# A change to a kernel

A Trainium2 kernel in raw Bass. Each change is traced through the code before it is run; then its result is given, and at the end why.

## The inputs

The reference program's inputs, by name, type and shape:

~~~text
L0_attn_x: float32 [4, 512, 256]
L0_attn_B: float32 [128, 256]
L0_attn_C: float32 [256, 128]
L0_attn_D: float32 [256]
L0_ffn_gate_w: float32 [8, 256]
L0_ffn_w1: float32 [8, 512, 256]
L0_ffn_w2: float32 [8, 256, 512]
L0_ffn_w3: float32 [8, 512, 256]
L0_c: float32 [4, 256]
L0_wmod: float32 [256, 1536]
~~~

## The kernel

This version passes the check below. Parts that the changes do not touch are left out, as marked.

~~~python
from contextlib import ExitStack
import concourse.bass as bass
from concourse import mybir
P = 128
BATCH, SEQ, D, NSTATE = 4, 512, 256, 128
E, I, TOPK = 8, 512, 2
TOKENS = BATCH * SEQ
TILES = TOKENS // P
PB = SEQ // P
KD = D // P
KI = I // P
SLOT_TILES = TOKENS * TOPK // P + E - 1
ALWAYS = TOKENS * TOPK // P + E // 2
W3 = KD * I
W2 = 2 * W3
WSTEP = W2 + KI * D
MROW = 3 * D
PIECES = 3
GROUPS = 4
ROWS = 4
EPS = 1e-5
JITTER2 = 0.02
FAR = -3.0e38
# ... lines 24 to 28 left out
ALU = mybir.AluOpType
ACT = mybir.ActivationFunctionType
AX_X = mybir.AxisListType.X
C_ID = 0
C_UP = C_ID + P
C_IOTA = C_UP + P
C_TOK = C_IOTA + P
C_TIE = C_TOK + 2 * TILES
C_TRASH = C_TIE + E
C_BEFORE = C_TRASH + 1
C_END = C_BEFORE + E * E
def build(nc, x_in, bT_in, c_in, dT_in, gw_in, w_in, cond_in, wmod_in, const_in, out):
    ctx = ExitStack()
    with ctx:
        def sb(name, cols, dt=F32):
            return ctx.enter_context(nc.sbuf_tensor(name, [P, cols], dt))
        def sem(name):
            return ctx.enter_context(nc.semaphore(name))
        h2_dram = nc.dram_tensor("h2_gb_rows", (TOKENS, 2 * D), F32, kind="Internal").ap()
        mod_dram = nc.dram_tensor("mod_rows", (BATCH, 3 * D), F32, kind="Internal").ap()
        w = sb("experts", E * WSTEP)
        x = sb("x", TILES * D)
        wmod = sb("wmod", 2 * KD * MROW)
        const = sb("const", C_END)
        bT = sb("bT", KD * NSTATE)
        c_nat = sb("c_nat", KD * NSTATE)
# ... lines 55 to 58 left out
        WC = KD * BATCH
# ... lines 60 to 87 left out
        R = PB * E
        TE = TILES * E
        NP = TOPK * TILES
        logit = sb("logit", 2 * TE)
        logit_abs = sb("logit_abs", TE)
        top = sb("top", NP)
        tie = sb("tie", TE)
        tie_max = sb("tie_max", TILES)
# ... lines 96 to 99 left out
        expo = sb("expo", 2 * TE)
        expo_sum = sb("expo_sum", NP)
        gate = sb("gate", NP)
        both = sb("both", TE, BF16)
        upper_b = sb("upper_b", P, BF16)
        ones_b = sb("ones_b", P, BF16)
        slot_of = sb("slot_of", TE)
        slot_pick = sb("slot_pick", 2 * TE)
        slot = sb("slot", NP)
        slot_i = sb("slot_i", NP, I32)
        lo_i = sb("lo_i", NP, I32)
        hi_i = sb("hi_i", NP, I32)
        lo_h = sb("lo_h", NP, F16)
        lo_hot = attn_w[:, :].bitcast(F16)[:, 0:NP * P]
        cnt_i = sb("cnt_i", E, I32)
        tiles_i = sb("tiles_i", E, I32)
# ... lines 116 to 118 left out
        end_tile = sb("end_tile", E)
        hi_h = sb("hi_h", NP, F16)
        gate_hi = sb("gate_hi", NP, F16)
        gate_lo = sb("gate_lo", NP, F16)
        gate_rest = sb("gate_rest", NP)
        iota_h = sb("iota_h", P, F16)
        past = sb("past", SLOT_TILES * E)
# ... lines 126 to 130 left out
        HV = 3 * SLOT_TILES
        hi_hot = sb("hi_hot", NP * SLOT_TILES, F16)
        hi_val = wmod[:, :].bitcast(F16)[:, 0:NP * HV]
        slot_tab = sb("slot_tab", HV)
        slot_gate = sb("slot_gate", SLOT_TILES)
# ... lines 136 to 147 left out
        actT = rest[:, 2 * D + 2 * I:2 * D + 2 * I + KI * P]
        ident = const[:, C_ID:C_ID + P]
        bank = [ctx.enter_context(nc.psum_tensor(f"bank{n}", [P, 512], F32)) for n in range(8)]
        xhatT_ps = bank[0:2]
# ... lines 152 to 169 left out
        cond_loaded = sem("cond_loaded")
        x_first_loaded = sem("x_batch0_loaded")
        x_second_loaded = sem("x_batch1_loaded")
        x_rest_loaded = sem("x_rest_loaded")
        small_loaded = sem("small_weights_loaded")
        wmod_a_loaded = sem("wmod_a_loaded")
        wmod_b_loaded = sem("wmod_b_loaded")
        warm_set = sem("warm_up_operand_set")
        w_loaded = sem("expert_weights_loaded")
        consts_set = sem("pool_constants_set")
        mod_stored = sem("mod_rows_stored")
        mod_spread = sem("mod_rows_spread")
        cond_done = sem("silu_of_cond_done")
        row_a_ready = sem("mod_rows_a_psum_ready")
        row_b_ready = sem("mod_rows_b_psum_ready")
        row_a_done = sem("mod_rows_a_copied")
        row_b_done = sem("mod_rows_b_copied")
        modrow_done = sem("mod_rows_done")
        col_a_ready = sem("mod_cols_a_psum_ready")
        col_b_ready = sem("mod_cols_b_psum_ready")
        modcol_done = sem("mod_cols_done")
        ga_d_ready = sem("ga_times_D_ready")
        c_scaled_ready = sem("c_scaled_ready")
        c_ga_ps_ready = sem("c_ga_psum_ready")
        c_ga_ready = sem("c_ga_ready")
        diag_ready = sem("diag_ready")
        var_ready = sem("var_eps_ready")
        rstd_ready = sem("rstd_ready")
        var2_ready = sem("var_eps2_ready")
        rstd2_ready = sem("rstd2_ready")
        shift2_ready = sem("shift2_ready")
        xhat_ready = sem("xhat_ready")
        xhatT_ready = sem("xhatT_psum_ready")
        hT_ready = sem("hT_ready")
        state_ps_ready = sem("state_psum_ready")
        state_ready = sem("state_ready")
        attn_ready = sem("attn_psum_ready")
        x1_ready = sem("x1_ready")
        xhat2_ready = sem("xhat2_ready")
        h2_scaled = sem("h2_scaled")
        h2_ready = sem("h2_ready")
        h2T_ps_ready = sem("h2T_psum_ready")
        h2T_ready = sem("h2T_ready")
        logits_ready = sem("logits_psum_ready")
        logits_out = sem("logits_copied")
        h2_stored = [sem("h2_rows_stored_even"), sem("h2_rows_stored_odd")]
        gb_stored = sem("gb_rows_stored")
        x1_stored = sem("x1_stored_to_output")
        both_ready = sem("both_choices_ready")
        dve_done = sem("vector_step_done")
        below_ready = sem("distances_ready")
        expo_ready = sem("exponentials_ready")
        keep_ready = sem("keep_masks_ready")
        sum_step = sem("sums_of_exponentials_step")
        gate_ready = sem("gates_ready")
        gate_hi_ready = sem("gates_high_part_ready")
        gate_rest_ready = sem("gates_rest_ready")
        gate_lo_ready = sem("gates_low_part_ready")
        rank_ready = sem("ranks_psum_ready")
        count_ready = sem("expert_totals_ready")
        lo_hot_ready = sem("slot_in_tile_one_hots_ready")
        tok_vals_ready = sem("token_values_ready")
        table_ps_ready = sem("slot_table_psum_ready")
        from_ready = sem("rows_to_fetch_ready")
        table_ready = sem("slot_tables_ready")
        hots_ready = sem("slot_tile_one_hots_ready")
        gate_vals_ready = sem("gate_values_ready")
        idx_ready = sem("row_indices_copied")
        rows_loaded = [sem(f"rows_gathered{n}") for n in range(ROWS)]
        rowsT_ps_ready = sem("rowsT_psum_ready")
        rowsT_ready = sem("rowsT_ready")
        up1_ready = sem("up1_psum_ready")
        up3_ready = sem("up3_psum_ready")
        silu_ready = sem("silu_ready")
        act_ready = sem("act_ready")
        actT_ps_ready = sem("actT_psum_ready")
        actT_ready = sem("actT_ready")
        y_ready = sem("y_psum_ready")
        y_gated_ready = sem("y_gated_ready")
        y_added = sem("y_added_to_output")
        block = ctx.enter_context(nc.Block())
        UNROLL = 4
        LAST = ALWAYS - 1
        HEAD = 2 + (LAST - 2) % UNROLL
        assert UNROLL == ROWS and (LAST - HEAD) % UNROLL == 0
        MORE = range(ALWAYS, SLOT_TILES)
        def slots_used(engine):
            return engine.value_load(tiles_used[0:1, 0:1], min_val=0, max_val=SLOT_TILES)
        @block.sync
        def _(sp):
            def x_rows(ap, b, n):
                return ap[b * SEQ:(b + n) * SEQ, :].rearrange("(j p) d -> p j d", p=P)
            def tiles(t, b, n):
                return t[:, b * PB * D:(b + n) * PB * D].rearrange("p (j d) -> p j d", d=D)
            def load_piece(n):
                part = WSTEP // PIECES
                sp.dma_start(w[:, bass.ds(n * part, part)], w_in[:, bass.ds(n * part, part)]).then_inc(w_loaded, 16)
            half = KD * MROW
            sp.dma_start(cond[:, :], cond_in).then_inc(cond_loaded, 16)
            sp.dma_start(tiles(x, 0, 1), x_rows(x_in, 0, 1)).then_inc(x_first_loaded, 16)
            sp.dma_start(wmod[:, 0:half], wmod_in[:, 0:half]).then_inc(wmod_a_loaded, 16)
            sp.dma_start(const[:, :], const_in).then_inc(const_loaded, 16)
            sp.dma_start(c_nat[:, :], c_in).then_inc(small_loaded, 16)
            sp.dma_start(bT[:, :], bT_in).then_inc(small_loaded, 16)
            sp.dma_start(dT[:, :], dT_in).then_inc(small_loaded, 16)
            sp.dma_start(gw[:, :], gw_in).then_inc(small_loaded, 16)
            sp.dma_start(wmod[:, half:2 * half], wmod_in[:, half:2 * half]).then_inc(wmod_b_loaded, 16)
            sp.dma_start(tiles(x, 1, 1), x_rows(x_in, 1, 1)).then_inc(x_second_loaded, 16)
            sp.dma_start(tiles(x, 2, 2), x_rows(x_in, 2, 2)).then_inc(x_rest_loaded, 16)
            sp.wait_ge(modrow_done, 1)
            sp.dma_start(mod_dram, mod_row[0:BATCH, MROW:2 * MROW]).then_inc(mod_stored, 16)
            sp.wait_ge(mod_stored, 16)
            sp.dma_start(mod_all[:, :], mod_dram.rearrange("(a b) c -> a (b c)", a=1).to_broadcast((P, BATCH * MROW)))\
                .then_inc(mod_spread, 16)
            sp.wait_ge(mod_spread, 16)
            with sp.Fori(0, BATCH) as b:
                sp.dma_start(h2_dram[bass.ds(b * SEQ, SEQ), D:2 * D].rearrange("(j p) d -> p j d", p=P),
                             mod_all[:, bass.ds(b * MROW + 2 * D, D)].unsqueeze(1).to_broadcast((P, PB, D)))\
                    .then_inc(gb_stored, 16)
            for n in range(PIECES):
                load_piece(n)
            with sp.Fori(0, BATCH // 2) as pair:
                for odd in range(2):
                    b = pair * 2 + odd
                    sp.wait_ge(x1_ready, 2 * b + 2)
# ... lines 295 to 304 left out
        NG = NP // GROUPS
        SUM_STEPS = 4
        assert E == 1 << (SUM_STEPS - 1)
        CHOICE_PARTS = ((0, TILES - PB), (TILES - PB, TILES))
        def by_tile(ap, g):
            return ap[:, g * NG:(g + 1) * NG].unsqueeze(2).to_broadcast((P, NG, SLOT_TILES))
        def tile_hots(g):
            return hi_hot[:, g * NG * SLOT_TILES:(g + 1) * NG * SLOT_TILES].rearrange("p (n s) -> p n s", s=SLOT_TILES)
        def tile_values(g, m):
            vals = hi_val[:, g * NG * HV:(g + 1) * NG * HV].rearrange("p (n v) -> p n v", v=HV)
            return vals[:, :, m * SLOT_TILES:(m + 1) * SLOT_TILES]
        @block.gpsimd
        def _(pool):
# ... lines 318 to 321 left out
            def power1(b):
                pool.wait_ge(var_ready, b + 1)
                pool.tensor_tensor(rstd[:, :], var_eps[:, :], minus_half[:, :], ALU.pow).then_inc(rstd_ready, 1)
            def power2(b):
                pool.wait_ge(var2_ready, b + 1)
                if b:
                    pool.wait_ge(xhat2_ready, PB * b)
                pool.tensor_tensor(rstd2[:, :], var_eps2[:, :], minus_half[:, :], ALU.pow).then_inc(rstd2_ready, 1)
                pool.wait_ge(rstd2_ready, b + 1)
                pool.tensor_tensor(shift2[:, :], minus_mean2[:, :], rstd2[:, :], ALU.mult).then_inc(shift2_ready, 1)
            def row(b, m):
                return mod_all[:, b * MROW + m * D:b * MROW + (m + 1) * D].unsqueeze(1).to_broadcast((P, PB, D))
            def h2_tiles(b):
                return h2[:, (b % 2) * PB * D:(b % 2 + 1) * PB * D].rearrange("p (j d) -> p j d", d=D)
            def scale_h2(b):
                pool.wait_ge(xhat2_ready, PB * (b + 1))
                if b >= 2:
                    pool.wait_ge(h2_stored[b % 2], 16 * (b // 2))
                pool.tensor_tensor(h2_tiles(b), xhat2[b % 2].rearrange("p (j d) -> p j d", d=D), row(b, 1), ALU.mult)\
                    .then_inc(h2_scaled, 1)
            def shift_h2(b):
                pool.wait_ge(h2_scaled, b + 1)
                pool.tensor_tensor(h2_tiles(b), h2_tiles(b), row(b, 0), ALU.add).then_inc(h2_ready, 1)
# ... lines 345 to 361 left out
            pool.wait_ge(keep_ready, 2 * TOPK)
            pool.tensor_tensor(keep[:, :], keep[:, :], expo[:, :], ALU.mult).then_inc(sum_step, 1)
            kept = keep[:, :].rearrange("p (n e) -> p n e", e=E)
            for step in range(1, SUM_STEPS):
# ... lines 366 to 371 left out
            pool.wait_ge(gate_lo_ready, 1)
            for g in range(GROUPS):
                pool.wait_ge(hots_ready, g + 1)
                for m, val in enumerate((gate_hi, gate_lo)):
                    pool.tensor_tensor(tile_values(g, m + 1), tile_hots(g), by_tile(val, g), ALU.mult)\
                        .then_inc(gate_vals_ready, 1)
            copies = pool.alloc_register("index_copies")
            def copy_index(now, table, s, count):
                pool.tensor_copy(now, table[:, bass.ds(s, 1)]).then_inc(idx_ready, 1)
                if count is None:
                    pool.reg_add(copies, copies, 1)
                    count = copies
                pool.wait_ge(gb_stored, 16 * BATCH)
                pool.wait_ge(idx_ready, count)
            def fetch(s, h, count=None):
                copy_index(from_now[:, h:h + 1], row_from, s, count)
                pool.indirect_dma_start(rows[h], None, h2_dram,
                                        bass.IndirectOffsetOnAxis(ap=from_now[:, h:h + 1], axis=0))\
                    .then_inc(rows_loaded[h], 16)
            def add_back(s, count=None):
                pool.wait_ge(y_gated_ready, s + 1)
                copy_index(to_now[:, :], row_to, s, count)
                pool.indirect_dma_start(out, bass.IndirectOffsetOnAxis(ap=to_now[:, :], axis=0), y_gated,
                                        None, compute_op=ALU.add).then_inc(y_added, 16)
# ... lines 396 to 438 left out
        def _(act):
            act.wait_ge(cond_loaded, 16)
            act.activation(cond_silu[:, :], cond[:, :], ACT.Silu).then_inc(cond_done, 1)
            def modulate(b):
                for k in range(KD):
                    act.wait_ge(xhatT_ready, KD * b + k + 1)
                    act.activation(hT[:, k * SEQ:(k + 1) * SEQ], xhatT_ps[k][:, :], ACT.Identity,
                                   bias=mod_col[:, k * BATCH + b:k * BATCH + b + 1],
                                   scale=mod_col[:, WC + k * BATCH + b:WC + k * BATCH + b + 1]).then_inc(hT_ready, 1)
            def state(b):
                act.wait_ge(state_ps_ready, b + 1)
                act.activation(stateT[:, :], state_ps[:, :], ACT.Tanh).then_inc(state_ready, 1)
            def normalize2(b):
                act.wait_ge(shift2_ready, b + 1)
                if b >= 2:
                    act.wait_ge(h2_scaled, b - 1)
                    act.wait_ge(h2T_ps_ready, b - 1)
                for q in range(PB):
                    act.activation(xhat2[b % 2][:, q * D:(q + 1) * D], x[:, (b * PB + q) * D:(b * PB + q + 1) * D], ACT.Identity,
                                   bias=shift2[:, q:q + 1], scale=rstd2[:, q:q + 1]).then_inc(xhat2_ready, 1)
            def modulate2(b):
                for k in range(KD):
                    act.wait_ge(h2T_ps_ready, b + 1)
                    act.activation(h2T[:, k * SEQ:(k + 1) * SEQ], h2T_ps[k][:, :], ACT.Identity,
                                   bias=mod_col[:, 3 * WC + k * BATCH + b:3 * WC + k * BATCH + b + 1],
                                   scale=mod_col[:, 4 * WC + k * BATCH + b:4 * WC + k * BATCH + b + 1]).then_inc(h2T_ready, 1)
            act.wait_ge(row_a_ready, 1)
            act.activation(mod_row[0:BATCH, 2 * D:3 * D], row_a_ps[1][0:BATCH, 0:D], ACT.Copy).then_inc(row_a_done, 1)
            act.wait_ge(modcol_done, 1)
            modulate(0)
            def diagonals(b):
                for k in range(KD):
                    last = act.activation(diag[:, b * D + k * P:b * D + (k + 1) * P], ident, ACT.Copy,
                                          scale=ga_d[:, k * BATCH + b:k * BATCH + b + 1])
                last.then_inc(diag_ready, 1)
            def copy_c_ga(n):
                act.wait_ge(c_ga_ps_ready, n + 1)
                act.activation(c_ga[:, n * 512:(n + 1) * 512], c_ga_ps[n][:, :], ACT.Copy).then_inc(c_ga_ready, 1)
            act.wait_ge(const_loaded, 16)
            act.wait_ge(ga_d_ready, 1)
            diagonals(0)
            copy_c_ga(0)
            state(0)
            copy_c_ga(1)
            for b in range(1, BATCH):
                diagonals(b)
            for b in range(BATCH):
                if b + 1 < BATCH:
                    act.wait_ge(attn_ready, 2 * (b + 1))
                    modulate(b + 1)
                    state(b + 1)
                if b == 1:
                    act.wait_ge(modcol_done, 2)
                if b >= 2:
                    act.wait_ge(logits_ready, b - 1)
                if b >= 1:
                    modulate2(b - 1)
                normalize2(b)
            act.wait_ge(logits_ready, BATCH - 1)
            modulate2(BATCH - 1)
            for n, (j0, j1) in enumerate(CHOICE_PARTS):
                for c in range(TOPK):
                    cols = slice(c * TE + j0 * E, c * TE + j1 * E)
                    act.wait_ge(below_ready, TOPK * n + c + 1)
                    act.activation(expo[:, cols], below[:, cols], ACT.Exp, scale=-1.0).then_inc(expo_ready, 1)
            act.wait_ge(gate_ready, 1)
            act.activation(gate_hi[:, :], gate[:, :], ACT.Copy).then_inc(gate_hi_ready, 1)
            act.wait_ge(gate_rest_ready, 1)
            act.activation(gate_lo[:, :], gate_rest[:, :], ACT.Copy, scale=2048.0).then_inc(gate_lo_ready, 1)
            for g in range(GROUPS):
                act.wait_ge(hots_ready, g + 1)
                for n in range(NG):
                    act.activation(tile_values(g, 0)[:, n, :], tile_hots(g)[:, n, :], ACT.Copy,
                                   scale=const[:, C_TOK + g * NG + n:C_TOK + g * NG + n + 1]).then_inc(tok_vals_ready, 1)
            act.activation(cond_silu[:, :], cond[:, :], ACT.Silu)
            def copy_rowsT(s):
                act.wait_ge(rowsT_ps_ready, s + 1)
                act.activation(rowsT, rowsT_ps[:, 0:KD * P], ACT.Copy).then_inc(rowsT_ready, 1)
            act.wait_ge(table_ready, 1)
            used = slots_used(act)
            copy_rowsT(0)
            def tile(s, more=True):
                act.wait_ge(up1_ready, s + 1)
                act.activation(silu, up1_ps[:, :], ACT.Silu).then_inc(silu_ready, 1)
                if more:
                    copy_rowsT(s + 1)
                act.wait_ge(actT_ps_ready, s + 1)
                act.activation(actT, actT_ps[:, :], ACT.Copy).then_inc(actT_ready, 1)
            for s in range(HEAD):
                tile(s)
            with act.Fori(0, (LAST - HEAD) // UNROLL) as r:
                s0 = r * UNROLL + HEAD
                for u in range(UNROLL):
                    tile(s0 + u)
            tile(LAST, False)
            with act.If(used > ALWAYS):
                copy_rowsT(ALWAYS)
                for s in MORE:
                    tile(s, s + 1 < SLOT_TILES)
        @block.tensor
        def _(pe):
            def transpose_xhat(b):
                pe.wait_ge(xhat_ready, b + 1)
                for k in range(KD):
                    for q in range(PB):
                        last = pe.transpose(xhatT_ps[k][:, q * P:(q + 1) * P],
                                            xhat[:, q * D + k * P:q * D + (k + 1) * P], ident)
                    last.then_inc(xhatT_ready, 1)
            def mod_rows(ps, half):
                for n, (col, width) in enumerate(((0, 512), (512, 256))):
                    for k in range(KD):
                        c0 = (half * KD + k) * MROW + col
                        last = pe.matmul(ps[n][0:BATCH, 0:width], cond_silu[:, k * BATCH:(k + 1) * BATCH],
                                         wmod[:, c0:c0 + width], start=(k == 0), stop=(k == KD - 1))
                return last
            def mod_columns(ps, ms):
                for n, m in enumerate(ms):
                    for c in range(KD):
                        last = pe.matmul(ps[:, n * WC + c * BATCH:n * WC + (c + 1) * BATCH],
                                         mod_row[0:BATCH, m * D + c * P:m * D + (c + 1) * P], ident[0:BATCH, 0:BATCH],
                                         start=True, stop=True)
                return last
            def keep_warm(n):
                for _ in range(n):
                    pe.matmul(warm_ps[:, :], warm_in[:, 0:P], warm_in[:, :], start=True, stop=True)
            def state_in(b):
                for k in range(KD):
                    pe.wait_ge(hT_ready, KD * b + k + 1)
                    last = pe.matmul(state_ps[:, :], bT[:, k * NSTATE:(k + 1) * NSTATE], hT[:, k * SEQ:(k + 1) * SEQ],
                                     start=(k == 0), stop=(k == KD - 1))
                last.then_inc(state_ps_ready, 1)
            def attn(b):
# ... lines 571 to 583 left out
            def transpose_xhat2(b):
                for q in range(PB):
                    pe.wait_ge(xhat2_ready, PB * b + q + 1)
                    for k in range(KD):
                        last = pe.transpose(h2T_ps[k][:, q * P:(q + 1) * P],
                                            xhat2[b % 2][:, q * D + k * P:q * D + (k + 1) * P], ident)
                last.then_inc(h2T_ps_ready, 1)
            def logits(b):
                pe.wait_ge(h2T_ready, KD * (b + 1))
                for q in range(PB):
                    for k in range(KD):
                        last = pe.matmul(logit_ps[:, q * E:(q + 1) * E],
                                         h2T[:, k * SEQ + q * P:k * SEQ + (q + 1) * P], gw[:, k * E:(k + 1) * E],
                                         start=(k == 0), stop=(k == KD - 1))
                last.then_inc(logits_ready, 1)
# ... lines 599 to 603 left out
            pe.wait_ge(const_loaded, 16)
            transpose_xhat(0)
            pe.wait_ge(row_a_done, 2)
            mod_columns(col_a_ps, (0, 1, 2)).then_inc(col_a_ready, 1)
            pe.wait_ge(wmod_b_loaded, 16)
            mod_rows(row_b_ps, 1).then_inc(row_b_ready, 1)
            def transpose_c(n):
                pe.wait_ge(hT_ready, n + 1)
                pe.wait_ge(c_scaled_ready, n + 1)
                for i in range(4):
                    last = pe.transpose(c_ga_ps[n][:, i * P:(i + 1) * P], c_scaled[:, (4 * n + i) * P:(4 * n + i + 1) * P],
                                        ident)
                last.then_inc(c_ga_ps_ready, 1)
            transpose_c(0)
            pe.wait_ge(small_loaded, 64)
            state_in(0)
            transpose_c(1)
            for b in range(BATCH):
                if b >= 1:
                    pe.wait_ge(x1_ready, 2 * b)
                attn(b)
                if b == 0:
                    pe.wait_ge(c_ga_ready, 2)
                if b + 1 < BATCH:
                    transpose_xhat(b + 1)
                if b == 0:
                    pe.wait_ge(row_b_done, 2)
                    pe.wait_ge(modcol_done, 1)
                    mod_columns(col_b_ps, (3, 4)).then_inc(col_b_ready, 1)
                if b >= 2:
                    pe.wait_ge(h2T_ready, KD * (b - 1))
                if b >= 1:
                    transpose_xhat2(b - 1)
                if b + 1 < BATCH:
                    state_in(b + 1)
                if b == 2:
                    pe.wait_ge(modcol_done, 2)
                if b >= 3:
                    pe.wait_ge(logits_out, b - 2)
                if b >= 2:
                    logits(b - 2)
            keep_warm(6)
            pe.wait_ge(logits_out, BATCH - 2)
            logits(BATCH - 2)
            transpose_xhat2(BATCH - 1)
            keep_warm(5)
            pe.wait_ge(logits_out, BATCH - 1)
            logits(BATCH - 1)
            keep_warm(10)
            pe.wait_ge(both_ready, 2)
            for j in range(TILES):
                last = pe.matmul(count_ps, ones_b[:, :], both[:, j * E:(j + 1) * E],
                                 start=(j == 0), stop=(j == TILES - 1))
            last.then_inc(count_ready, 1)
            pe.matmul(rank_ps, upper_b[:, :], both[:, :], start=True, stop=False)
            for d in range(1, TILES):
                last = pe.matmul(rank_ps[:, d * E:TE], ones_b[:, :], both[:, 0:TE - d * E],
                                 start=False, stop=(d == TILES - 1))
            last.then_inc(rank_ready, 1)
            keep_warm(28)
            for g in range(GROUPS):
                pe.wait_ge(lo_hot_ready, g + 1)
                pe.wait_ge(tok_vals_ready, NG * (g + 1))
                pe.wait_ge(gate_vals_ready, 2 * (g + 1))
                for n in range(g * NG, (g + 1) * NG):
                    last = pe.matmul(tab_ps[:, 0:HV], lo_hot[:, n * P:(n + 1) * P], hi_val[:, n * HV:(n + 1) * HV],
                                     start=(n == 0), stop=(n == NP - 1))
                if g == GROUPS - 2:
                    keep_warm(3)
            last.then_inc(table_ps_ready, 1)
            keep_warm(19)
            def transpose_rows(s, h, count):
                pe.wait_ge(rows_loaded[h], count)
                for k in range(KD):
                    last = pe.transpose(rowsT_ps[:, k * P:(k + 1) * P], rows[h][:, k * P:(k + 1) * P], ident)
                last.then_inc(rowsT_ps_ready, 1)
            def weights_needed(s):
                return pe.value_load(load_need[0:1, bass.ds(s, 1)], min_val=16 * PIECES, max_val=16 * PIECES * E)
            def up(s, off, need):
                pe.wait_ge(rowsT_ready, s + 1)
                pe.wait_ge(w_loaded, need)
                for m, ps, done in ((0, up1_ps, up1_ready), (W3, up3_ps, up3_ready)):
                    for k in range(KD):
                        last = pe.matmul(ps[:, :], rowsT[:, k * P:(k + 1) * P], w[:, bass.ds(off + m + k * I, I)],
                                         start=(k == 0), stop=(k == KD - 1))
                    last.then_inc(done, 1)
            def down(s, off):
                pe.wait_ge(actT_ready, s + 1)
                for k in range(KI):
                    last = pe.matmul(y_ps[:, 0:D], actT[:, k * P:(k + 1) * P], w[:, bass.ds(off + W2 + k * D, D)],
                                     start=(k == 0), stop=(k == KI - 1))
                last.then_inc(y_ready, 1)
            def transpose_act(s):
                pe.wait_ge(act_ready, s + 1)
                for k in range(KI):
                    last = pe.transpose(actT_ps[:, k * P:(k + 1) * P], act_[:, k * P:(k + 1) * P], ident)
                last.then_inc(actT_ps_ready, 1)
            def weight_column(s):
                return pe.value_load(expert_off[0:1, bass.ds(s, 1)], min_val=0, max_val=(E - 1) * WSTEP)
            pe.wait_ge(table_ready, 1)
            first_off, first_need = weight_column(0), weights_needed(0)
            transpose_rows(0, 0, 16)
            up(0, first_off, first_need)
            def step(s, h, count, off, with_down=True):
                off = off + [weight_column(s + 1)]
                need = weights_needed(s + 1)
                transpose_rows(s + 1, h, count)
                if with_down:
                    down(s - 1, off[0])
                transpose_act(s)
                up(s + 1, off[2], need)
                return off[1:]
            off = [None, first_off]
            off = step(0, 1, 16, off, False)
            for s in range(1, HEAD):
                if s >= 2:
                    pe.wait_ge(y_gated_ready, s - 1)
                off = step(s, (s + 1) % ROWS, 16 * ((s + 1) // ROWS + 1), off)
            with pe.Fori(0, (LAST - HEAD) // UNROLL) as r:
                s0 = r * UNROLL + HEAD
                off = [weight_column(s0 - 1), weight_column(s0)]
                for u in range(UNROLL):
                    s = s0 + u
                    pe.wait_ge(y_gated_ready, s - 1)
                    off = step(s, (HEAD + u + 1) % ROWS, 16 * (r + (HEAD + u + 1) // ROWS + 1), off)
            def finish(last):
                pe.wait_ge(y_gated_ready, last - 1)
                down(last - 1, weight_column(last - 1))
                transpose_act(last)
                pe.wait_ge(y_gated_ready, last)
                down(last, weight_column(last))
# ... lines 735 to 745 left out
        def _(dve):
            steps = [0]
            def link(ins):
                ins.then_inc(dve_done, 1)
                steps[0] += 1
                dve.wait_ge(dve_done, steps[0])
            def x_tile(b, q):
                return x[:, (b * PB + q) * D:(b * PB + q + 1) * D]
            def moments(st, mv):
                for q in range(PB):
                    last = dve.bn_aggr(mv[:, q * 2:(q + 1) * 2], st[:, q * 6:(q + 1) * 6])
                link(last)
            def statistics(b):
                for q in range(PB):
                    last = dve.bn_stats(stats[:, q * 6:(q + 1) * 6], x_tile(b, q))
                link(last)
                moments(stats, mean_var)
                dve.tensor_scalar(var_eps[:, :], mean_var[:, 1:2 * PB:2], EPS, None, ALU.add).then_inc(var_ready, 1)
            def normalize(b):
                dve.wait_ge(rstd_ready, b + 1)
                if b:
                    dve.wait_ge(xhatT_ready, KD * b)
                for q in range(PB):
                    last = dve.tensor_scalar(xhat[:, q * D:(q + 1) * D], x_tile(b, q),
                                             mean_var[:, 2 * q:2 * q + 1], rstd[:, q:q + 1],
                                             ALU.subtract, ALU.mult)
                last.then_inc(xhat_ready, 1)
            def residual(b):
# ... lines 774 to 782 left out
                if b:
                    dve.wait_ge(shift2_ready, b)
                dve.tensor_scalar(minus_mean2[:, :], mean_var2[:, 0:2 * PB:2], -1.0, None, ALU.mult)
                dve.tensor_scalar(var_eps2[:, :], mean_var2[:, 1:2 * PB:2], EPS, None, ALU.add).then_inc(var2_ready, 1)
            def copy_logits(b):
                dve.wait_ge(logits_ready, b + 1)
                dve.tensor_copy(logit[:, b * R:(b + 1) * R], logit_ps).then_inc(logits_out, 1)
            def clamp_gate(out_, in_, t_sign, t_abs):
                dve.tensor_scalar(t_sign, in_, 0.0, 2.0, ALU.is_ge, ALU.mult)
                link(dve.scalar_tensor_tensor(t_abs, in_, -1.0, in_, ALU.mult, ALU.max))
                link(dve.tensor_scalar(t_abs, t_abs, 0.25, None, ALU.max))
                return dve.scalar_tensor_tensor(out_, t_sign, -1.0, t_abs, ALU.add, ALU.mult)
            dve.wait_ge(x_first_loaded, 16)
            statistics(0)
# ... lines 797 to 801 left out
            dve.wait_ge(const_loaded, 16)
            dve.tensor_copy(upper_b[:, :], const[:, C_UP:C_UP + P])
            dve.tensor_copy(iota_h[:, :], const[:, C_IOTA:C_IOTA + P])
            dve.wait_ge(col_a_ready, 1)
            dve.tensor_copy(mod_col[:, 0:3 * WC], col_a_ps[:, 0:3 * WC]).then_inc(modcol_done, 1)
# ... lines 807 to 810 left out
            dve.tensor_tensor(ga_d[:, :].rearrange("p (k b) -> p k b", b=BATCH),
                              ga.rearrange("p (k b) -> p k b", b=BATCH),
                              dT[:, :].unsqueeze(2).to_broadcast((P, KD, BATCH)), ALU.mult).then_inc(ga_d_ready, 1)
            for b in range(BATCH):
                for k in range(KD):
                    last = dve.tensor_scalar(c_scaled[:, (b * KD + k) * P:(b * KD + k + 1) * P],
                                             c_nat[:, k * P:(k + 1) * P],
                                             mod_col[:, 2 * WC + k * BATCH + b:2 * WC + k * BATCH + b + 1], None, ALU.mult)
                if b % 2:
                    last.then_inc(c_scaled_ready, 1)
# ... lines 821 to 845 left out
            def je(ap):
                return ap.rearrange("p (j e) -> p j e", e=E)
            def part(t, c, j0, j1, width=E):
                return t[:, (c * TILES + j0) * width:(c * TILES + j1) * width]
            def choose(j0, j1):
                n = j1 - j0
                tie_w = const[:, C_TIE:C_TIE + E].unsqueeze(1).to_broadcast((P, n, E))
                ties = je(part(tie, 0, j0, j1))
                tie_top = part(tie_max, 0, j0, j1, 1)
                link(dve.scalar_tensor_tensor(part(logit_abs, 0, j0, j1), part(logit, 0, j0, j1), -1.0,
                                              part(logit, 0, j0, j1), ALU.mult, ALU.max))
                for c in range(TOPK):
                    score, picks = je(part(logit, c, j0, j1)), je(part(pick, c, j0, j1))
                    tops = part(top, c, j0, j1, 1)
                    link(dve.tensor_reduce(tops, score, AX_X, ALU.max))
                    link(dve.tensor_tensor(picks, score, tops.unsqueeze(2).to_broadcast((P, n, E)), ALU.is_equal))
                    link(dve.tensor_tensor(ties, picks, tie_w, ALU.mult))
                    link(dve.tensor_reduce(tie_top, ties, AX_X, ALU.max))
                    link(dve.tensor_tensor(picks, ties, tie_top.unsqueeze(2).to_broadcast((P, n, E)), ALU.is_equal))
                    if c == 0:
                        link(dve.scalar_tensor_tensor(je(part(logit, 1, j0, j1)), picks, FAR, score, ALU.mult, ALU.add))
                dve.tensor_tensor(part(both, 0, j0, j1), part(pick, 0, j0, j1), part(pick, 1, j0, j1), ALU.add)\
                    .then_inc(both_ready, 1)
            def thresholds(j0, j1, n_before):
                n = j1 - j0
                for c in range(TOPK):
                    tops = part(top, c, j0, j1, 1).unsqueeze(2).to_broadcast((P, n, E))
                    far, scales = je(part(below, c, j0, j1)), je(part(scale, c, j0, j1))
                    dve.tensor_tensor(far, tops, je(part(logit, c, j0, j1)), ALU.subtract).then_inc(below_ready, 1)
                    link(dve.tensor_tensor(scales, je(part(logit_abs, 0, j0, j1)), tops, ALU.max))
                    dve.wait_ge(below_ready, n_before + c + 1)
                    dve.scalar_tensor_tensor(je(part(keep, c, j0, j1)), scales, JITTER2, far,
                                             ALU.mult, ALU.is_ge).then_inc(keep_ready, 1)
            copy_logits(BATCH - 2)
            dve.wait_ge(logits_out, BATCH - 1)
            choose(*CHOICE_PARTS[0])
            thresholds(*CHOICE_PARTS[0], 0)
            copy_logits(BATCH - 1)
            dve.wait_ge(logits_out, BATCH)
            choose(*CHOICE_PARTS[1])
            thresholds(*CHOICE_PARTS[1], TOPK)
            dve.wait_ge(count_ready, 1)
            link(dve.tensor_scalar(cnt_i[:, :], count_ps, float(P - 1), None, ALU.add))
            link(dve.tensor_scalar(tiles_i[:, :], cnt_i[:, :], 7, None, ALU.arith_shift_right))
            link(dve.tensor_copy(tiles_of[:, :], tiles_i[:, :]))
            link(dve.tensor_tensor(je(tiles_before[:, :]), tiles_of[:, :].unsqueeze(1).to_broadcast((P, E, E)),
                                   je(const[:, C_BEFORE:C_BEFORE + E * E]), ALU.mult))
            link(dve.tensor_reduce(first_slot[:, :], je(tiles_before[:, :]), AX_X, ALU.add))
            dve.wait_ge(rank_ready, 1)
            link(dve.tensor_tensor(je(slot_of[:, :]), je(rank_ps), first_slot[:, :].unsqueeze(1).to_broadcast((P, TILES, E)),
                                   ALU.add))
            link(dve.tensor_tensor(slot_pick[:, :].rearrange("p (c r) -> p c r", r=TE),
                                   pick[:, :].rearrange("p (c r) -> p c r", r=TE),
                                   slot_of[:, :].unsqueeze(1).to_broadcast((P, TOPK, TE)), ALU.mult))
            link(dve.tensor_reduce(slot[:, :], je(slot_pick[:, :]), AX_X, ALU.add))
            link(dve.tensor_copy(slot_i[:, :], slot[:, :]))
            dve.tensor_scalar(lo_i[:, :], slot_i[:, :], P - 1, None, ALU.bitwise_and)
            link(dve.tensor_scalar(hi_i[:, :], slot_i[:, :], 7, None, ALU.arith_shift_right))
            dve.tensor_copy(lo_h[:, :], lo_i[:, :])
            link(dve.tensor_copy(hi_h[:, :], hi_i[:, :]))
            dve.wait_ge(sum_step, SUM_STEPS)
            dve.reciprocal(gate[:, :], expo_sum[:, :]).then_inc(gate_ready, 1)
            for g in range(GROUPS):
                dve.tensor_tensor(tile_hots(g), iota_h[:, 0:SLOT_TILES].unsqueeze(1).to_broadcast((P, NG, SLOT_TILES)),
                                  by_tile(hi_h, g), ALU.is_equal).then_inc(hots_ready, 1)
                dve.tensor_tensor(lo_hot[:, g * NG * P:(g + 1) * NG * P].rearrange("p (n l) -> p n l", l=P),
                                  iota_h[:, :].unsqueeze(1).to_broadcast((P, NG, P)),
                                  lo_h[:, g * NG:(g + 1) * NG].unsqueeze(2).to_broadcast((P, NG, P)), ALU.is_equal)\
                    .then_inc(lo_hot_ready, 1)
            link(dve.tensor_scalar(end_tile[:, :], first_slot[:, :], 1.0 / P, None, ALU.mult))
            link(dve.tensor_tensor(end_tile[:, :], end_tile[:, :], tiles_of[:, :], ALU.add))
            iota = const[:, C_IOTA:C_IOTA + P]
            link(dve.tensor_tensor(past[0:1, :].rearrange("p (s e) -> p s e", e=E),
                                   iota[0:1, 0:SLOT_TILES].unsqueeze(2).to_broadcast((1, SLOT_TILES, E)),
                                   end_tile[0:1, :].unsqueeze(1).to_broadcast((1, SLOT_TILES, E)), ALU.is_ge))
            link(dve.tensor_reduce(expert_f[0:1, :], past[0:1, :].rearrange("p (s e) -> p s e", e=E), AX_X, ALU.add))
            link(dve.tensor_scalar(expert_f[0:1, :], expert_f[0:1, :], float(E - 1), None, ALU.min))
            dve.tensor_copy(tiles_used[0:1, :], end_tile[0:1, E - 1:E])
            dve.tensor_scalar(expert_off[0:1, :], expert_f[0:1, :], float(WSTEP), None, ALU.mult)
            dve.tensor_scalar(load_need[0:1, :], expert_f[0:1, :], 16.0 * PIECES, 16.0 * PIECES, ALU.mult, ALU.add)
            dve.wait_ge(table_ps_ready, 1)
            dve.tensor_scalar(row_from[:, :], tab_ps[:, 0:SLOT_TILES], -1.0, 0.0, ALU.add, ALU.max).then_inc(from_ready, 1)
            link(dve.tensor_copy(slot_tab[:, :], tab_ps[:, 0:HV]))
            token1 = slot_tab[:, 0:SLOT_TILES]
            link(dve.tensor_scalar(empty[:, :], token1, 0.0, const[:, C_TRASH:C_TRASH + 1], ALU.is_equal, ALU.mult))
            dve.scalar_tensor_tensor(row_to[:, :], token1, -1.0, empty[:, :], ALU.add, ALU.add)\
                .then_inc(table_ready, 1)
            link(dve.scalar_tensor_tensor(slot_gate[:, :], slot_tab[:, 2 * SLOT_TILES:3 * SLOT_TILES], 1.0 / 2048.0,
                                          slot_tab[:, SLOT_TILES:2 * SLOT_TILES], ALU.mult, ALU.add))
            def gate_up(s):
                dve.wait_ge(silu_ready, s + 1)
                dve.wait_ge(up3_ready, s + 1)
                dve.tensor_tensor(act_, silu, up3_ps[:, :], ALU.mult).then_inc(act_ready, 1)
            def gate_y(s, h, wait_added=True):
                dve.wait_ge(y_ready, s + 1)
                if wait_added:
                    dve.wait_ge(y_added, 16 * s)
                dve.scalar_tensor_tensor(y_gated, y_ps[:, 0:D], slot_gate[:, bass.ds(s, 1)], rows[h][:, D:2 * D],
                                         ALU.mult, ALU.mult).then_inc(y_gated_ready, 1)
            used = slots_used(dve)
            gate_up(0)
            gate_up(1)
            gate_y(0, 0, False)
            for s in range(2, HEAD):
                gate_up(s)
                gate_y(s - 1, (s - 1) % ROWS)
            with dve.Fori(0, (LAST - HEAD) // UNROLL) as r:
                s0 = r * UNROLL + HEAD
                for u in range(UNROLL):
                    gate_up(s0 + u)
                    gate_y(s0 + u - 1, (HEAD + u - 1) % ROWS)
            gate_up(LAST)
            gate_y(LAST - 1, (LAST - 1) % ROWS)
            gate_y(LAST, LAST % ROWS)
            with dve.If(used > ALWAYS):
                gate_up(ALWAYS)
                for s in MORE[1:]:
                    gate_up(s)
                    gate_y(s - 1, (s - 1) % ROWS)
                gate_y(SLOT_TILES - 1, (SLOT_TILES - 1) % ROWS)
def kernel(**inputs):
    import numpy as np
    import concourse.bacc as bacc
    from concourse.bass_utils import run_bass_kernel_spmd
    def rows_by_chunk(a):
        c = a.shape[0] // P
        return np.ascontiguousarray(a.reshape(c, P, -1).transpose(1, 0, 2).reshape(P, -1))
    def experts(a):
        t = a.transpose(0, 2, 1)
        e, n, m = t.shape
        return t.reshape(e, n // P, P, m).transpose(2, 0, 1, 3).reshape(P, e, -1)
    arr = {k: np.asarray(v) for k, v in inputs.items()}
    const = np.zeros((P, C_END), np.float32)
    const[:, C_ID:C_ID + P] = np.eye(P)
    const[:, C_UP:C_UP + P] = np.triu(np.ones((P, P)), 1)
    const[:, C_IOTA:C_IOTA + P] = np.arange(P)
    const[:, C_TOK:C_TOK + 2 * TILES] = 1 + np.arange(P)[:, None] + P * np.tile(np.arange(TILES), 2)
    const[:, C_TIE:C_TIE + E] = E - np.arange(E)
    const[:, C_BEFORE:C_BEFORE + E * E] = P * np.tril(np.ones((E, E)), -1).reshape(1, -1)
    const[:, C_TRASH] = TOKENS + 1 + np.arange(P)
    feeds = {
        "x_in": np.ascontiguousarray(arr["L0_attn_x"].reshape(TOKENS, D)),
# ... lines 988 to 993 left out
        "wmod_in": np.concatenate([rows_by_chunk(arr["L0_wmod"][:, h * MROW:(h + 1) * MROW]) for h in range(2)], axis=1),
        "const_in": const,
    }
    nc = bacc.Bacc("TRN2", target_bir_lowering=False, num_devices=1)
    aps = [nc.dram_tensor(n, a.shape, F32, kind="ExternalInput").ap() for n, a in feeds.items()]
    out = nc.dram_tensor("out", (TOKENS + P, D), F32, kind="ExternalOutput").ap()
# ... lines 1000 to 1003 left out
~~~

## The check

Each version is built for the chip and then run in the instruction-level simulator with its race detector on. The run must end, and the outputs must be finite and agree with the reference within bounds. A version can fail by a data race, a semaphore race, a deadlock, NaN or inf, wrong values, a read of memory that it has not written, or a refusal by the build. The simulator fills memory that was never written with NaN and refuses most reads of bytes that still belong to an earlier tile.

## Change 1, to the kernel above

~~~diff
--- before.py
+++ after.py
@@ -505,7 +505,7 @@
             act.activation(gate_hi[:, :], gate[:, :], ACT.Copy).then_inc(gate_hi_ready, 1)
             act.wait_ge(gate_rest_ready, 1)
             act.activation(gate_lo[:, :], gate_rest[:, :], ACT.Copy, scale=2048.0).then_inc(gate_lo_ready, 1)
-            for g in range(GROUPS):
+            for g in range(GROUPS - 1):
                 act.wait_ge(hots_ready, g + 1)
                 for n in range(NG):
                     act.activation(tile_values(g, 0)[:, n, :], tile_hots(g)[:, n, :], ACT.Copy,
@@ -912,6 +912,9 @@
                                   iota_h[:, :].unsqueeze(1).to_broadcast((P, NG, P)),
                                   lo_h[:, g * NG:(g + 1) * NG].unsqueeze(2).to_broadcast((P, NG, P)), ALU.is_equal)\
                     .then_inc(lo_hot_ready, 1)
+            dve.wait_ge(hots_ready, GROUPS)
+            dve.tensor_tensor(tile_values(GROUPS - 1, 0), tile_hots(GROUPS - 1),
+                              by_tile(const[:, C_TOK:C_TOK + NP], GROUPS - 1), ALU.mult).then_inc(tok_vals_ready, NG)
             link(dve.tensor_scalar(end_tile[:, :], first_slot[:, :], 1.0 / P, None, ALU.mult))
             link(dve.tensor_tensor(end_tile[:, :], end_tile[:, :], tiles_of[:, :], ALU.add))
             iota = const[:, C_IOTA:C_IOTA + P]
~~~

### Trace

1. The diff, hunk by hunk.
- Hunk 1 (ScalarE): the token-value loop runs g = 0..2 instead of 0..3. It drops `act.wait_ge(hots_ready, 4)`, eight activations into `tile_values(3, 0)` of `hi_val` and eight increments of `tok_vals_ready`.
- Hunk 2 (VectorE): adds `wait_ge(hots_ready, GROUPS)` and one `tensor_tensor` that reads `hi_hot` group 3 and `const[:, C_TOK:C_TOK + NP]`, writes `tile_values(3, 0)` and increments `tok_vals_ready` by NG.

2. Numbers. TILES = 16, NP = 32, GROUPS = 4, NG = 8, SLOT_TILES = 32 + 7 = 39, HV = 117.

3. Same values and shapes? The old scale for n was column `C_TOK + 24 + n`. `by_tile(const[:, C_TOK:C_TOK + 32], 3)` takes columns 24:32 of the slice, broadcast to (128, 8, 39). The region is `2 * TILES` = 32 wide, so the slice stays inside it. Output and `tile_hots(3)` are (128, 8, 39) too. Token values reach 1 + 127 + 128·15 = 2048, written as F16 as before. The products agree.

4. Operand legality. An F16 input, an fp32 input and an F16 output, all in SBUF from partition 0, so both inputs start in one quadrant. The compute increment is 8; the Trainium skill (Trainium Kernel Development and Optimization) gives compute increments as 1 and does not say whether a larger one is refused. This stays an open risk.

5. Are the new instruction's inputs written first? `dve.wait_ge(const_loaded, 16)` comes earlier on VectorE. `hi_hot` group 3 is written by the fourth `is_equal`, which raises `hots_ready` to 4, and the added `wait_ge(hots_ready, GROUPS)` covers that same-engine read. Only VectorE increments `hots_ready`, so the wait is reachable.

6. Overlap on `hi_val`. The Pool writes `tile_values(3, 1)` and `tile_values(3, 2)`, columns 39:117 of each block of 117; the new write uses columns 0:39. They are disjoint. `hi_val` aliases `wmod`, last read by `mod_rows(row_b_ps, 1)` on TensorE; later TensorE work raises `rank_ready`, which VectorE has waited for before this point. That reuse is ordered.

7. Waits that go with the removed group. ScalarE loses `hots_ready >= 4`. Its next instructions are the `cond_silu` activation and `act.wait_ge(table_ready, 1)`, which follows all four groups anyway. Nothing is left uncovered there.

8. `tok_vals_ready` totals. ScalarE now gives 24 increments of 1, VectorE one of 8: total 32. TensorE waits `pe.wait_ge(tok_vals_ready, NG * (g + 1))`, that is 8, 16, 24, 32. The last is reached, so no deadlock, and 32 needs every increment.

9. Can the waits for 8, 16 and 24 be met by the wrong increments? What holds back the VectorE increment: `sum_step >= 4`, the reciprocal that raises `gate_ready`, the four-group loop and `hots_ready >= 4`. It waits on nothing from ScalarE's token loop and nothing from TensorE's table loop. What holds back ScalarE's increments: `gate_ready`, then `gate_rest_ready`, then `gate_lo`, then `hots_ready >= g + 1`. The two sources are unordered.
- g = 0: VectorE's +8 alone meets the wait for 8, with none of ScalarE's eight writes of `tile_values(0, 0)` done.
- g = 1: +8 and ScalarE's group 0 make 16; group 1 may be unwritten.
- g = 2: +8 and groups 0 and 1 make 24; group 2 may be unwritten.
- g = 3: 32 needs all; sound.

10. Does a neighbouring wait close it? `lo_hot_ready >= g + 1` is VectorE only. `gate_vals_ready >= 2 * (g + 1)` comes from the Pool, which waits `gate_lo_ready` and `hots_ready`. `gate_lo` is issued on ScalarE before the token loop, so this tells nothing of the token activations. No printed line orders the +8 after TensorE's first three waits or after ScalarE's 24 increments. The increment of `gate_rest_ready` and the Pool's lines 366 to 371 are left out; they precede `gate_lo_ready`, hence the token loop.

11. Consequence. After an ambiguous wait, the matmul reading `hi_val[:, n * HV:(n + 1) * HV]` is unordered with ScalarE's write of columns 0:39 of that block: a data race, and possibly stale `wmod` bytes in the slot table. Both follow the wait in TensorE's stream.

12. Weighing. Values, shapes, aliasing and totals hold. The waits for 8, 16 and 24 can each be met by different sets of increments, whatever the schedule, and they precede the matmul reads they were meant to guard. The data race on `hi_val` ranks second; a refusal of the increment of 8 is only possible. The forecast is a semaphore race on `tok_vals_ready`.

Verdict before the run: it fails with a semaphore race (chance of passing: 5 in 100).

### Result

The version failed with a semaphore race.

~~~text
SemaphoreRace: DVE (I-2549) increments semaphore 163:token_values_ready from 24 to 32 and is not ordered after PE (I-1123)'s wait for it >= 8, which can be met by Activation (I-653) (incremented it to 1), Activation (I-654) (incremented it to 2), Activation (I-655) (incremented it to 3), Activation (I-656) (incremented it to 4), Activation (I-657) (incremented it to 5), Activation (I-658) (incremented it to 6), Activation (I-659) (incremented it to 7), Activation (I-660) (incremented it to 8) and also by this update: on hardware the wait may pass after either.
~~~

## Trying a fix

Step 9 of the trace already found this fault. DVE (I-2549) is the added `tensor_tensor`, whose increment by NG takes semaphore 163 from 24 to 32 in the simulated order; PE (I-1123) is the g = 0 wait for 8, which Activation (I-653) to (I-660) should meet alone.

~~~diff
--- before.py
+++ after.py
@@ -230,4 +230,5 @@
         lo_hot_ready = sem("slot_in_tile_one_hots_ready")
         tok_vals_ready = sem("token_values_ready")
+        tok_last_ready = sem("last_group_token_values_ready")
         table_ps_ready = sem("slot_table_psum_ready")
         from_ready = sem("rows_to_fetch_ready")
@@ -664,5 +665,8 @@
             for g in range(GROUPS):
                 pe.wait_ge(lo_hot_ready, g + 1)
-                pe.wait_ge(tok_vals_ready, NG * (g + 1))
+                if g < GROUPS - 1:
+                    pe.wait_ge(tok_vals_ready, NG * (g + 1))
+                else:
+                    pe.wait_ge(tok_last_ready, 1)
                 pe.wait_ge(gate_vals_ready, 2 * (g + 1))
                 for n in range(g * NG, (g + 1) * NG):
@@ -915,5 +919,5 @@
             dve.wait_ge(hots_ready, GROUPS)
             dve.tensor_tensor(tile_values(GROUPS - 1, 0), tile_hots(GROUPS - 1),
-                              by_tile(const[:, C_TOK:C_TOK + NP], GROUPS - 1), ALU.mult).then_inc(tok_vals_ready, NG)
+                              by_tile(const[:, C_TOK:C_TOK + NP], GROUPS - 1), ALU.mult).then_inc(tok_last_ready, 1)
             link(dve.tensor_scalar(end_tile[:, :], first_slot[:, :], 1.0 / P, None, ALU.mult))
             link(dve.tensor_tensor(end_tile[:, :], end_tile[:, :], tiles_of[:, :], ALU.add))
~~~

Each semaphore now has one producer: ScalarE's 24 increments meet the waits for 8, 16 and 24, and VectorE's single increment meets the g = 3 wait. TensorE has passed 24 by then, so all four groups stay covered. The increment of 8 is gone. One semaphore more should fit in 256, as `token_values_ready` is number 163. A fault in the new VectorE instruction hidden by the first is the remaining risk, and a small one. Chance of passing: 93 in 100.

The patched version passed the check.

The pass confirms that the semaphore race is gone and that the extra semaphore is accepted; the patched version was not run on a chip. The patch cures the fault: the waits for 8, 16 and 24 count ScalarE's increments alone, and `tok_last_ready` guards group 3. Group 3's token values stay on VectorE, with no added wait there. It gives up only one semaphore, and the printed code shows no other place to mend.

## Why change 1 failed

The deciding rule is the one behind the message: an increment that a wait did not count, and that can help to meet it in place of those that it counted, has to be ordered after that wait, or after the increments that it counted. Before the change, ScalarE alone raised `tok_vals_ready`, in the order of the groups, and that protected every threshold.

A chip is exposed too (not run): the Trainium skill (Trainium Architecture — The Big Picture) states that engines run in parallel and synchronise only through semaphores, so an early pass lets the matmul read unwritten token columns of `hi_val`, which alias `wmod`.

The trace in hindsight. Step 9 decided it, and step 10 ruled out `lo_hot_ready` and `gate_vals_ready` as cover. The doubt of step 4 is settled for the build and simulator: the increment of 8 was accepted, as the message shows it carried out; on a chip it is not run. The data race on `hi_val` of step 11 was not reported for the patched version, where each wait has one source again. That pass agrees with steps 3, 5 and 6, whose lines it keeps apart from the semaphore incremented. Step 10 rested partly on left-out lines, the increment of `gate_rest_ready`, without effect on the finding.

To carry over. When part of a producer's work moves to another engine and still increments the same counting semaphore, test every intermediate wait on it, not only the total: each threshold must be unreachable without the writes it guards, or the moved work needs its own semaphore.
